# A change to a kernel

A Trainium2 kernel in raw Bass. Each change is traced through the code before it is run; then its result is given, and at the end why.

## The kernel

This version passes the check below. Parts that the changes do not touch are left out, as marked.

~~~python
from contextlib import ExitStack
import numpy as np
import concourse.bass as bass
from concourse import mybir
F32 = mybir.dt.float32
F16 = mybir.dt.float16
BF16 = mybir.dt.bfloat16
U32 = mybir.dt.uint32
I32 = mybir.dt.int32
ALU = mybir.AluOpType
ACT = mybir.ActivationFunctionType
AX_X = mybir.AxisListType.X
P = 128
# ... lines 14 to 23 left out
def hybrid_layer(nc, x, qkv, o_proj, gamma, beta, d_param, log_dt, a_real_log, a_imag, c_re, c_im,
                 gate_w, up_w, down_w, gate_scale, up_scale, down_scale, out):
    B, S, H = x.shape
    KEY = qkv.shape[1] // 3
    I = gate_w.shape[1]
    N = a_imag.shape[1]
    T = S // P
    C = H // P
    M = I // P
    K = B * T
# ... lines 34 to 36 left out
    with ctx:
        def sb(name, shape, dt=F32):
            return ctx.enter_context(nc.sbuf_tensor(name, shape, dt))
        def sem(name):
            return ctx.enter_context(nc.semaphore(name))
# ... lines 42 to 45 left out
        x3 = x_plus
        x4 = x_in
        normed = sb("normed", [P, K, H])
        h_rows = sb("h_rows", [P, T, H])
# ... lines 50 to 68 left out
        gate16 = sb("gate16", [P, C, I], F16)
        up16 = sb("up16", [P, C, I], F16)
        down_q = down_raw
        down16 = sb("down16", [P, M, H], BF16)
        largest = sb("largest", [P, 4])
        beyond = sb("beyond", [P, 4])
        down_scale_all = sb("down_scale_all", [P, H])
        ident = sb("ident", [P, P])
# ... lines 77 to 81 left out
        pos_half = sb("pos_half", [P, M])
# ... lines 83 to 85 left out
        scale_rows = sb("scale_rows", [2 * M, P])
        scales = sb("scales", [P, 2 * M])
        gate_scales, up_scales = scales[:, 0:M], scales[:, M:2 * M]
        stats = sb("stats", [P, 4, K, 6])
        mean_var = sb("mean_var", [P, 4, K, 2])
        var_eps = sb("var_eps", [P, 5, K])
        rstd = sb("rstd", [P, 5, K])
        one_rstd = sb("one_rstd", [P, K])
        std = sb("std", [P, K])
        mean_rstd = sb("mean_rstd", [P, 4, K])
        neg_mean_rstd = sb("neg_mean_rstd", [P, 4, K])
        neg_x_plus = sb("neg_x_plus", [P, K])
        bound = sb("bound", [P, 8, M])
        up_scales_fit = sb("up_scales_fit", [P, M])
        h_head = sb("h_head", [P, C, S], F16)
        h_tail = sb("h_tail", [P, C, S], F16)
        silu_table = sb("silu_table", [P, 1])
        gated = sb("gated", [P, 2, S])
        FUSED = 4
        fused = sb("fused", [P, FUSED, S])
        f_head = sb("f_head", [P, M, S], F16)
        f_tail = sb("f_tail", [P, M, S], F16)
# ... lines 108 to 112 left out
        taps_all = sb("taps_all", [P, 2, H])
        x_lag = sb("x_lag", [P, T, H])
        psum = ctx.enter_context(nc.psum_tensor("psum", [P, 8, 512], F32))
# ... lines 116 to 124 left out
        ident_ready, consts_ready = sem("ident_ready"), sem("consts_ready")
        params_turned, params_ready = sem("params_turned"), sem("params_ready")
        scales_turned, scales_ready = sem("scales_turned"), sem("scales_ready")
        dve_step = sem("dve_step")
# ... lines 129 to 135 stand in the diff
        wqk_made, wvo_made, wqk_ready, wvo_ready = sem("wqk_made"), sem("wvo_made"), sem("wqk_ready"), sem("wvo_ready")
        g_made, g_by_act, g_by_dve = sem("g_made"), sem("g_by_act"), sem("g_by_dve")
        v_made, v_by_act, v_by_dve = sem("v_made"), sem("v_by_act"), sem("v_by_dve")
        x_plus_ready = sem("x_plus_ready")
# ... lines 140 to 144 left out
        beyond_ready, beyond_summed, beyond_read = sem("beyond_ready"), sem("beyond_summed"), sem("beyond_read")
# ... lines 146 to 149 left out
        h_turned, h_head_ready, h_tail_ready = sem("h_turned"), sem("h_head_ready"), sem("h_tail_ready")
        gate_made, up_made, gated_ready = sem("gate_made"), sem("up_made"), sem("gated_ready")
        fused_ready, f_head_ready = sem("fused_ready"), sem("f_head_ready")
        f_tail_by_pool, f_tail_by_dve = sem("f_tail_by_pool"), sem("f_tail_by_dve")
# ... lines 154 to 161 stand in the diff
        BANK_V = [[2, 3], [4, 5]]
        BANK_S, BANK_PT, BANK_O = [6, 7], [2, 3], [0, 1]
        raws = (gate_raw, up_raw, down_raw)
        I_ALL = slice(0, C * I)
# ... lines 166 to 168 left out
        BANK_H, BANK_GATE, BANK_UP, BANK_DOWN = [4, 5], [6, 2], [7, 3], [0, 1]
        x_tiles = x.rearrange("b (t p) h -> p (b t) h", p=P)
        out_tiles = out.rearrange("b (t p) h -> p (b t) h", p=P)
        tile_of = [(b, t) for b in range(B) for t in range(T)]
        BANK_LAST = BANK_DOWN + BANK_H
        def down_columns(n, t):
            if n == 2 * B - 1:
                return psum[:, BANK_LAST[t], 0:H]
            return psum[:, BANK_DOWN[t // 2], H * (t % 2):H * (t % 2) + H]
        HALVES = (slice(0, S // 2), slice(S // 2, S))
        def parts_of(n, m):
            return enumerate(HALVES) if n == 2 * B - 1 and m == M - 1 else [(0, slice(0, S))]
        block = ctx.enter_context(nc.Block())
        @block.sync
        def _(sp):
# ... lines 184 to 205 left out
            sp.dma_start(down_scale_all[:], down_scale.partition_broadcast(P)).then_inc(down_scale_loaded, 16)
            def store(tiles):
                sp.dma_start(out_tiles[:, tiles, :], x4[:, tiles, :]).then_inc(out_stored, 16)
# ... lines 209 to 218 left out
        def _(pool):
            count = [0]
            def step(ins):
                count[0] += 1
                ins.then_inc(pool_step, 1)
                pool.wait_ge(pool_step, count[0])
            step(pool.memset(ident[:], 0.0))
            pool.affine_select(out=ident[:], in_=ident[:], compare_op=ALU.not_equal, fill=1.0, base=0,
                               pattern=[[-1, P]], channel_multiplier=1).then_inc(ident_ready, 1)
            step(pool.memset(neg_half[:], -0.5))
            def inverse_std(n, k, count=1, twice=False, negative_mean=False, with_std=False):
                pool.wait_ge(stats_ready[n], k + count)
                factor, eps = (1.0 + EPS, EPS * EPS) if twice else (1.0, EPS)
                mark(pool.tensor_scalar(var_eps[:, n, k:k + count], mean_var[:, n, k:k + count, 1], factor, eps, ALU.mult, ALU.add))
                if negative_mean:
                    mark(pool.tensor_scalar(mean_rstd[:, n, k:k + count], mean_var[:, n, k:k + count, 0], -1.0, 1.0,
                                            ALU.mult, ALU.mult))
                settle()
                power = pool.tensor_tensor(rstd[:, n, k:k + count], var_eps[:, n, k:k + count], neg_half[:, 0:count], ALU.pow)
                power.then_inc(rstd_ready[n], count)
# ... lines 239 to 249 stand in the diff
            def settle():
                pool.wait_ge(pool_step, count[0])
            at = lambda n: s4d[:, n, 0:HN]
            omega, cr, ci, decay = s4d_in[:, 1, :], s4d_in[:, 2, :], s4d_in[:, 3, :], at(7)
            def product(n, left, right, op=ALU.mult):
                mark(pool.tensor_tensor(at(n), left, right, op))
            def taps_begin():
# ... lines 257 to 262 left out
                mark(pool.tensor_scalar(at(18), at(17), 1.0, 1.0, ALU.add, ALU.mult))
# ... lines 264 to 270 left out
                product(21, at(20), at(17), ALU.add)
# ... lines 272 to 275 left out
                mark(pool.tensor_scalar(at(35), at(21), 1.0, 1.0, ALU.add, ALU.mult))
                settle()
            def taps_middle():
                product(25, at(25), at(24), ALU.subtract)
                product(26, at(23), at(26), ALU.add)
# ... lines 281 to 286 left out
                product(32, at(31), at(30), ALU.subtract)
                product(34, at(33), at(34), ALU.add)
# ... lines 289 to 295 left out
                product(37, at(35), at(36), ALU.add)
                settle()
            def taps_end():
                parts = [s4d[:, n, 0:HN].rearrange("p (c n) -> p c n", c=C) for n in (33, 37)]
                width = N
                while width > 1:
                    width //= 2
                    for part in parts:
                        mark(pool.tensor_tensor(part[:, :, 0:width], part[:, :, 0:width], part[:, :, width:2 * width], ALU.add))
# ... lines 305 to 309 left out
            def constants():
# ... lines 311 to 316 left out
                pool.tensor_copy(ident16[:], ident[:]).then_inc(consts_ready, 1)
            def x_plus_scales():
# ... lines 319 to 322 left out
                pool.tensor_scalar(neg_x_plus[:], mean_rstd[:, 0, :], -1.0, 1.0, ALU.mult,
                                   ALU.mult).then_inc(x_plus_scales_ready, 1)
            pieces = [slice(S * n, S * n + S) for n in range(C * I // S)]
            def round_weight(w, rounded, ready):
                pool.wait_ge(grid_ready, w + 1)
                for part in pieces:
                    mark(pool.tensor_tensor(lifted[w][:, part], flat(raws[w])[:, part], grid[w][:, part], ALU.add))
                settle()
                for part in pieces:
                    last = pool.tensor_tensor(flat(rounded)[:, part], lifted[w][:, part], grid[w][:, part], ALU.subtract)
                last.then_inc(ready, 1)
            def angle_squares():
# ... lines 335 to 338 left out
                pool.tensor_scalar(at(15), at(10), -1.0, 1.0, ALU.mult, ALU.add)
                mark(pool.tensor_scalar(at(14), at(10), 2.0, 1.0, ALU.mult, ALU.mult))
                settle()
                pool.tensor_tensor(at(28), at(27), at(28), ALU.add).then_inc(angle_ready, 1)
# ... lines 343 to 347 left out
            round_weight(0, gate16, gate_up_ready)
            angle_squares()
            round_weight(1, up16, gate_up_ready)
# ... lines 351 to 357 left out
            for m in range(M):
# ... lines 359 to 364 left out
            def tail(n, m):
                pool.wait_ge(f_head_ready, M * n + m + 1)
                pool.tensor_tensor(f_tail[:, m, :], fused[:, m % FUSED, :], f_head[:, m, :],
                                   ALU.subtract).then_inc(f_tail_by_pool, 1)
            def residual(n, new, old, tiles, ready):
                for k in tiles:
                    pool.wait_ge(down_read, K * n + k + 1)
                    pool.tensor_tensor(new[:, k, :], scaled_down[:, k, :], old[:, k, :], ALU.add).then_inc(ready, 1)
            def lag_tap(t):
                pool.wait_ge(taps_loaded, 1)
                pool.wait_ge(z2_ready, t + 1)
                pool.tensor_tensor(x_lag[:, t, :], normed[:, t, :], taps_all[:, 1, :], ALU.mult).then_inc(lag_ready, 1)
            for n in range(2 * B):
                first = T * (n - 1)
                if n in (1, 2):
# ... lines 380 to 392 stand in the diff
                    if n == 3:
                        pool.wait_ge(mean_back, T)
                        residual(1, x4, x3, range(T), x4_by_pool)
                    tail(n, POOL_TAILS[n][1])
                    tail(n, POOL_TAILS[n][2])
            pool.wait_ge(mean_back, T + 2)
            residual(1, x4, x3, (T, T + 2), x4_by_pool)
        @block.scalar
        def _(act):
# ... lines 402 to 404 left out
            def turned(w):
                act.wait_ge(w_turned_pe, w + 1)
                act.activation(w_turned[:, w, :, :].rearrange("p c n -> p (c n)"), psum[:, BANK_WT[w], :],
                               ACT.Copy).then_inc(q_v_turned, 1)
            def xn_half(half):
                act.wait_ge(params_ready, 1)
                act.wait_ge(z_turned, half + 1)
                act.activation(xn_cols[:, 0, 0, HALVES[half]], psum[:, BANK_Z[0][0], HALVES[half]], ACT.Identity,
                               scale=gammas[:, 0:1], bias=betas[:, 0:1]).then_inc(xn_by_act, 1)
            def xn_second():
                act.wait_ge(z_turned, 3)
                act.activation(xn_cols[:, 1, 0, :], psum[:, BANK_Z[1][0], :], ACT.Identity, scale=gammas[:, 0:1],
                               bias=betas[:, 0:1]).then_inc(xn_by_act, 1)
            def g_first_half():
                act.wait_ge(g_made, 1)
                act.activation(g_cols[:, 0, :, HALVES[0]], psum[:, BANK_G[0][0], :].rearrange("p (j s) -> p j s", j=C),
                               ACT.Copy, scale=float(KEY) ** -0.5).then_inc(g_by_act, 1)
            def g_part():
                act.wait_ge(g_made, 3)
                act.activation(g_cols[:, 1, 0, :], psum[:, BANK_G[1][0], :], ACT.Copy,
                               scale=float(KEY) ** -0.5).then_inc(g_by_act, 1)
            def v_part(b):
                act.wait_ge(v_made, 2 * b + 1)
                act.activation(v_rows[:, b, 0:2, :].rearrange("p t n -> p (t n)"), psum[:, BANK_V[b][0], :],
                               ACT.Copy).then_inc(v_by_act, 1)
# ... lines 430 to 442 left out
            act.activation(wqk[:].rearrange("p c n -> p (c n)"), psum[:, BANK_WQK, :], ACT.Copy).then_inc(wqk_ready, 1)
            act.wait_ge(wvo_made, 1)
            act.activation(wvo[:].rearrange("p c n -> p (c n)"), psum[:, BANK_WVO, :], ACT.Copy).then_inc(wvo_ready, 1)
# ... lines 446 to 449 left out
            for k in range(T, K):
                act.wait_ge(shift_ready[0], k - T + 1)
                act.activation(normed[:, k, :], x_in[:, k, :], ACT.Identity, scale=rstd[:, 0, k:k + 1],
                               bias=neg_mean_rstd[:, 0, k:k + 1]).then_inc(z_by_act, 1)
# ... lines 454 to 460 left out
            act.activation(scales[:], psum[:, BANK_SCALES, 0:2 * M], ACT.Copy).then_inc(scales_ready, 1)
# ... lines 462 to 468 left out
            def normalise(n, k, source):
                t = k % T
                act.wait_ge(shift_ready[n], k + 1)
                act.activation(h_rows[:, k % T, :], source[:, k, :], ACT.Identity, scale=rstd[:, n, k:k + 1],
                               bias=neg_mean_rstd[:, n, k:k + 1]).then_inc(h_ready[t // 2], 1)
            def exp_scores(k):
# ... lines 475 to 478 left out
                act.activation(probs[:, k % 2, 0:W], psum[:, BANK_S[k % 2], 0:W], ACT.Exp,
                               bias=neg_max[:, k:k + 1], accum_out=row_sum[:, k:k + 1]).then_inc(probs_ready, 1)
            def copy_probs(k):
                W = P * (k % T + 1)
                act.wait_ge(probs_turned, k + 1)
                if k >= 2:
# ... lines 485 to 494 stand in the diff
            g_part()
            square_weights(1)
            copy_probs(0)
            v_part(1)
            for k in range(T):
                add_norm(k)
            for k in range(2, K):
                exp_scores(k)
                copy_probs(k - 1)
                if k < 2 + T:
                    add_norm(k + 2)
                if k >= 6:
# ... lines 507 to 513 stand in the diff
                act.activation(gated[:, m % 2, :], psum[:, BANK_GATE[m % 2], :], ACT.Silu,
                               scale=gate_scales[:, m:m + 1]).then_inc(gated_ready, 1)
            def head(n, m):
                for part, cols in parts_of(n, m):
                    act.wait_ge(fused_ready, M * n + m + part + 1)
                    act.activation(f_head[:, m, cols], fused[:, m % FUSED, cols], ACT.Copy).then_inc(f_head_ready, 1)
            def copy_taps():
                act.wait_ge(taps_spread, 1)
                act.activation(taps_all[:].rearrange("p k h -> p (k h)"), psum[:, BANK_H[0], :],
                               ACT.Copy).then_inc(taps_loaded, 1)
            def z_rows(k):
                act.wait_ge(shift_ready[2], k + 1)
                act.activation(normed[:, k, :], x2[:, k, :], ACT.Identity, scale=rstd[:, 2, k:k + 1],
                               bias=neg_mean_rstd[:, 2, k:k + 1]).then_inc(z2_ready, 1)
            def put_mean_back(k):
                act.activation(x3[:, k, :], x3[:, k, :], ACT.Identity, scale=1.0,
                               bias=mean_var[:, 2, k, 0:1]).then_inc(mean_back, 1)
# ... lines 531 to 537 stand in the diff
                gate(n, 2)
                head(n, 1)
                if n == 0:
                    for k in (T, T + 1):
                        normalise(1, k, x1)
                if n in (1, 2):
# ... lines 544 to 549 stand in the diff
                if n in (1, 2):
                    z_rows(tiles[2])
                    z_rows(tiles[3])
                head(n, 2)
# ... lines 554 to 561 left out
                if n in (1, 2):
                    normalise(3, tiles[0], x3)
                    normalise(3, tiles[1], x3)
                if n == 0:
# ... lines 566 to 571 stand in the diff
                head(n, 5)
            act.wait_ge(x4_by_dve, 2)
            act.dma_start(out_tiles[:, K - 1, :], x4[:, K - 1, :]).then_inc(out_stored, 16)
        @block.vector
        def _(dve):
            count = [0]
            def step(ins):
                count[0] += 1
                ins.then_inc(dve_step, 1)
                dve.wait_ge(dve_step, count[0])
            def mark(ins):
                count[0] += 1
                ins.then_inc(dve_step, 1)
            def settle():
                dve.wait_ge(dve_step, count[0])
            def tile_stats(n, tiles, source):
                for k in tiles:
                    mark(dve.bn_stats(stats[:, n, k, :], source[:, k, :]))
                settle()
                for k in tiles:
                    dve.bn_aggr(mean_var[:, n, k, :], stats[:, n, k, :]).then_inc(stats_ready[n], 1)
            def normalise(tiles):
                for k in tiles:
                    dve.wait_ge(rstd_ready[0], k + 1)
                    dve.tensor_scalar(normed[:, k, :], x_in[:, k, :], mean_var[:, 0, k, 0:1], rstd[:, 0, k:k + 1],
                                      ALU.subtract, ALU.mult).then_inc(z_ready, 1)
# ... lines 598 to 600 left out
            def copy_k():
                dve.wait_ge(w_turned_pe, 2)
                dve.tensor_copy(w_turned[:, 1, :, :].rearrange("p c n -> p (c n)"),
                                psum[:, BANK_WT[1], :]).then_inc(k_turned, 1)
            def copy_params():
                dve.wait_ge(params_turned, 1)
                dve.tensor_copy(params[:], psum[:, BANK_PARAMS, 0:3 * C]).then_inc(params_ready, 1)
                dve.wait_ge(params_ready, 1)
            def xn_half(half):
                dve.wait_ge(z_turned, half + 1)
                dve.tensor_scalar(xn_cols[:, 0, 1, HALVES[half]], psum[:, BANK_Z[0][1], HALVES[half]], gammas[:, 1:2],
                                  betas[:, 1:2], ALU.mult, ALU.add).then_inc(xn_by_dve, 1)
            def xn_second():
                dve.wait_ge(z_turned, 4)
                dve.tensor_scalar(xn_cols[:, 1, 1, :], psum[:, BANK_Z[1][1], :], gammas[:, 1:2], betas[:, 1:2],
                                  ALU.mult, ALU.add).then_inc(xn_by_dve, 1)
            def g_second_half():
                dve.wait_ge(g_made, 2)
                dve.tensor_scalar(g_cols[:, 0, :, HALVES[1]], psum[:, BANK_G[0][1], :].rearrange("p (j s) -> p j s", j=C),
                                  float(KEY) ** -0.5, None, ALU.mult).then_inc(g_by_dve, 1)
            def g_chunk():
                dve.wait_ge(g_made, 4)
                dve.tensor_scalar(g_cols[:, 1, 1, :], psum[:, BANK_G[1][1], :], float(KEY) ** -0.5, None,
                                  ALU.mult).then_inc(g_by_dve, 1)
            def v_half(b):
                dve.wait_ge(v_made, 2 * b + 2)
                dve.tensor_copy(v_rows[:, b, 2:4, :].rearrange("p t n -> p (t n)"),
                                psum[:, BANK_V[b][1], :]).then_inc(v_by_dve, 1)
            W2 = HN + C
            st = lambda n, w=HN: s4d[:, n, 0:w]
            def exp_reduce():
                dve.wait_ge(a_loaded, 32)
                step(dve.tensor_scalar(st(0, W2), e_in[:], LOG2E, ROUND, ALU.mult, ALU.add))
                step(dve.tensor_scalar(st(0, W2), st(0, W2), -ROUND, None, ALU.add))
                step(dve.scalar_tensor_tensor(out=st(1, W2), in0=st(0, W2), scalar=-LN2_HI, in1=e_in[:], op0=ALU.mult, op1=ALU.add))
                step(dve.scalar_tensor_tensor(out=st(2, W2), in0=st(0, W2), scalar=-LN2_LO, in1=st(1, W2), op0=ALU.mult, op1=ALU.add))
                step(dve.tensor_scalar(st(4, W2), st(0, W2), -127.0, 128.0, ALU.max, ALU.min))
                dve.tensor_scalar(two_k[:], st(4, W2), 127.0, 2.0**23, ALU.add, ALU.mult).then_inc(tanh_in, 1)
            def exp_finish():
                dve.wait_ge(tanh_in, 1)
                dve.wait_ge(tanh_out, 1)
                step(dve.tensor_scalar(st(4, W2), st(3, W2), -1.0, 1.0, ALU.mult, ALU.add))
                step(dve.reciprocal(st(5, W2), st(4, W2)))
                step(dve.scalar_tensor_tensor(out=st(6, W2), in0=st(3, W2), scalar=1.0, in1=st(5, W2), op0=ALU.add, op1=ALU.mult))
                step(dve.tensor_tensor(st(7, W2), st(6, W2), two_k[:].bitcast(F32), ALU.mult))
# ... lines 646 to 653 left out
            def reduce_angle():
                step(dve.tensor_scalar(st(14), st(13), 1.0 / (2.0 * np.pi), ROUND, ALU.mult, ALU.add))
                step(dve.tensor_scalar(st(14), st(14), -ROUND, None, ALU.add))
                for part in TWO_PI:
                    step(dve.scalar_tensor_tensor(out=st(13), in0=st(14), scalar=-part, in1=st(13), op0=ALU.mult, op1=ALU.add))
# ... lines 659 to 669 left out
            halves = [slice(M * H // 2 * n, M * H // 2 * (n + 1)) for n in range(2)]
            def lift_down(half):
                dve.wait_ge(grid_ready, 3)
                part = halves[half]
                mark(dve.tensor_tensor(flat(down_raw)[:, part], flat(down_raw)[:, part], grid[2][:, part], ALU.add))
            def lower_down(half):
                settle()
                part = halves[half]
                dve.tensor_tensor(flat(down_q)[:, part], flat(down_raw)[:, part], grid[2][:, part],
                                  ALU.subtract).then_inc(down_rounded, 1)
            def largest_weight(w):
                rounded = (gate16, up16, down_q)[w]
                mark(dve.tensor_reduce(largest[:, w:w + 1], flat(rounded), AX_X, ALU.max, apply_absolute_value=True))
            def mark_beyond():
                settle()
                step(dve.tensor_reduce(largest[:, 3:4], largest[:, 0:3], AX_X, ALU.max))
                dve.tensor_scalar(beyond[:, 0:1], largest[:, 3:4], FP8_LARGEST, None, ALU.is_gt).then_inc(beyond_ready, 1)
            def void_beyond():
                dve.wait_ge(beyond_summed, 1)
                dve.tensor_scalar(beyond[:, 1:2], psum[:, BANK_H[0], 0:1], 0.0, 3e38, ALU.is_gt,
                                  ALU.mult).then_inc(beyond_read, 1)
# ... lines 691 to 697 stand in the diff
                dve.tensor_scalar(bound[:, 1, :], psum[:, BANK_NORMS, M:2 * M], 2.26, 5e-4, ALU.mult,
                                  ALU.add).then_inc(norms_read, 1)
            def bound_gate_up():
                dve.wait_ge(norms_read, 1)
# ... lines 702 to 708 left out
                                         op0=ALU.mult, op1=ALU.mult).then_inc(bound_squared, 1)
            def fit_powers():
                dve.wait_ge(bound_ready, 1)
                step(dve.tensor_scalar(bound[:, 5, :].bitcast(U32), bound[:, 4, :].bitcast(U32), 0x7F800000, None, ALU.bitwise_and))
# ... lines 713 to 723 stand in the diff
                                  negate=True).then_inc(max_ready, 1)
            def attention_out(k):
                dve.wait_ge(probs_ready, k + 1)
                step(dve.reciprocal(inv_sum[:, k:k + 1], row_sum[:, k:k + 1]))
                dve.wait_ge(attn_made, k + 1)
                dve.wait_ge(x_plus_ready, k + 1)
                dve.scalar_tensor_tensor(out=x1[:, k, :], in0=psum[:, BANK_O[k % 2], 0:H], scalar=inv_sum[:, k:k + 1],
                                         in1=x_plus[:, k, :], op0=ALU.mult, op1=ALU.add).then_inc(x1_ready, 1)
# ... lines 732 to 759 left out
            for k in range(2, K):
# ... lines 761 to 771 left out
                    lift_down(0)
                if k == 5:
                    lift_down(1)
                    lower_down(0)
# ... lines 776 to 782 stand in the diff
            dve.wait_ge(down_rounded, 2)
            def ffn_scale(j):
                k, t = j % K, j % T
                dve.wait_ge(down_made, j // 2 + 1 if j < 3 * T else 3 * T // 2 + j % T + 1)
                dve.tensor_tensor(scaled_down[:, k, :], down_columns(j // T, t), down_scale_all[:], ALU.mult).then_inc(down_read, 1)
            def x2_stats(tiles):
                dve.wait_ge(x2_ready, tiles[-1] + 1)
                tile_stats(2, tiles, x2)
            def x3_stats(tiles):
                dve.wait_ge(x3_ready, tiles[-1] + 1)
                tile_stats(3, tiles, x3)
            def convolve(tiles):
                dve.wait_ge(taps_loaded, 1)
                for k in tiles:
                    dve.wait_ge(std_ready, k + 1)
                    dve.wait_ge(z2_ready, k + 1)
                    ins = dve.scalar_tensor_tensor(out=x3[:, k, :], in0=taps_all[:, 0, :], scalar=std[:, k:k + 1],
                                                   in1=normed[:, k, :], op0=ALU.add, op1=ALU.mult)
                    if k < T:
                        ins.then_inc(x3_ready, 1)
                    else:
                        mark(ins)
                if tiles[0] < T:
# ... lines 806 to 819 stand in the diff
                                             op0=ALU.mult, op1=ALU.mult).then_inc(fused_ready, 1)
            def tail(n, m):
                for part, cols in parts_of(n, m):
                    dve.wait_ge(f_head_ready, M * n + m + part + 1)
                    dve.tensor_tensor(f_tail[:, m, cols], fused[:, m % FUSED, cols], f_head[:, m, cols],
# ... lines 825 to 842 stand in the diff
                    tail(n, 0)
                    convolve(first)
                    x3_stats(first)
# ... lines 846 to 854 stand in the diff
                    if n == 0 or m > 0:
# ... lines 856 to 861 stand in the diff
                        largest_weight(POOL_TAILS[0].index(m))
                if n == 0:
# ... lines 864 to 869 stand in the diff
            for t in (0, 1):
                ffn_scale(3 * T + t)
            add_x3(1)
            for t in (2, 3):
# ... lines 874 to 876 left out
        def _(pe):
            def column(bank, start, width):
                return psum[:, bank, start:start + width]
            pe.wait_ge(ident_ready, 1)
            def warm_up(times):
                for n in range(times):
                    pe.transpose(column(BANK_NORMS, 0, P), ident[:], ident[:])
            warm_up(WARM_UP)
            def turn_w(w):
                pe.wait_ge(qkv_loaded, 16)
                for kc in range(C):
                    for c in range(C):
                        last = pe.transpose(column(BANK_WT[w], kc * H + c * P, P),
                                            qkv_sb[:, c, w * KEY + kc * P:w * KEY + kc * P + P], ident[:])
                last.then_inc(w_turned_pe, 1)
            def fold(bank, left, right):
                for c in range(C):
                    for kc in range(C):
                        last = pe.matmul(column(bank, c * H, H), w_turned[:, left, kc, c * P:c * P + P], right(kc),
                                         start=(kc == 0), stop=(kc == C - 1))
                return last
            def turn_z():
                for t in range(T):
                    pe.wait_ge(z_by_act, t + 1)
                    for c in range(C):
                        turned = pe.transpose(column(BANK_Z[1][c], t * P, P), normed[:, T + t, c * P:c * P + P], ident[:])
                        if t == T - 1:
                            turned.then_inc(z_turned, 1)
            def turn_z_half(half):
                for t in (2 * half, 2 * half + 1):
                    pe.wait_ge(z_ready, t + 1)
                    for c in range(C):
                        last = pe.transpose(column(BANK_Z[0][c], t * P, P),
                                            normed[:, t, c * P:c * P + P], ident[:])
                last.then_inc(z_turned, 1)
            def columns_there(made):
                pe.wait_ge(xn_by_act, made)
                pe.wait_ge(xn_by_dve, made)
            def make_g_half(half):
                columns_there(half + 1)
                for j in range(C):
                    for c in range(C):
                        last = pe.matmul(column(BANK_G[0][half], j * (S // 2), S // 2), wqk[:, c, j * P:j * P + P],
                                         xn_cols[:, 0, c, HALVES[half]], start=(c == 0), stop=(c == C - 1))
                last.then_inc(g_made, 1)
            def make_g():
                for j in range(C):
                    for c in range(C):
                        last = pe.matmul(column(BANK_G[1][j], 0, S), wqk[:, c, j * P:j * P + P], xn_cols[:, 1, c, :],
                                         start=(c == 0), stop=(c == C - 1))
                    last.then_inc(g_made, 1)
            def make_v(b, tiles=range(T)):
                for t in tiles:
                    for c in range(C):
                        last = pe.matmul(column(BANK_V[b][t // 2], H * (t % 2), H), xn_cols[:, b, c, t * P:t * P + P],
                                         wvo[:, c, :], start=(c == 0), stop=(c == C - 1))
                    if t % 2:
                        last.then_inc(v_made, 1)
# ... lines 935 to 938 left out
            pe.transpose(column(BANK_PARAMS, 0, 3 * C), param_rows[:], ident[0:3 * C, 0:3 * C]).then_inc(params_turned, 1)
# ... lines 940 to 951 left out
            def scores(k):
# ... lines 953 to 964 left out
                for j in range(C):
                    pe.matmul(column(BANK_S[k % 2], 0, W), g_cols[:, b, j, i * P:i * P + P], xn_cols[:, b, j, 0:W],
                              start=(j == 0), stop=(j == C - 1))
                pe.matmul(column(BANK_S[k % 2], i * P, P), ident16[:], mask[:], start=False, stop=True,
                          skip_group_check=True).then_inc(scores_made, 1)
            def turn_probs(k):
# ... lines 971 to 976 left out
                for t in range(k % T + 1):
                    last = pe.transpose(column(BANK_PT[k % 2], t * P, P), probs[:, k % 2, t * P:t * P + P], ident[:])
                last.then_inc(probs_turned, 1)
            def attend(k):
# ... lines 981 to 987 left out
                for t in range(i + 1):
                    last = pe.matmul(column(BANK_O[k % 2], 0, H), probs_cols[:, k % 2, t * P:t * P + P],
                                     v_rows[:, b, t, :], start=(t == 0), stop=(t == i))
                last.then_inc(attn_made, 1)
            def channel_norms():
                pe.wait_ge(squares_ready, 2)
                pe.wait_ge(v_by_dve, 2)
                for w in range(2):
                    for m in range(M):
                        for c in range(C):
                            last = pe.matmul(column(BANK_NORMS, M * w + m, 1), square[w][:, c * I + m * P:c * I + m * P + P],
                                             ones16[:, 0:1], start=(c == 0), stop=(c == C - 1))
                last.then_inc(norms_made, 1)
# ... lines 1001 to 1012 stand in the diff
            make_g_half(1)
            turn_z()
            make_v(0, (2, 3))
            columns_there(3)
            pe.wait_ge(scales_loaded, 32)
            pe.transpose(column(BANK_SCALES, 0, 2 * M), scale_rows[:], ident[0:2 * M, 0:2 * M]).then_inc(scales_turned, 1)
# ... lines 1019 to 1029 left out
            turn_h(0, 0, first=True)
            turn_probs(K - 1)
            attend(K - 2)
            turn_h(0, 1, first=True)
            attend(K - 1)
            pe.wait_ge(gate_up_ready, 2)
            def gate_up(n, m):
                for w, banks, made, read in ((gate16, BANK_GATE, gate_made, gated_ready), (up16, BANK_UP, up_made, fused_ready)):
                    if m >= 2:
# ... lines 1039 to 1055 stand in the diff
                for t in tiles:
                    for part in (f_head, f_tail):
                        last = pe.matmul(down_columns(n, t), part[:, m, t * P:t * P + P], down16[:, m, :],
                                         start=(m == 0 and (t % 2 == 0 or n == 2 * B - 1) and part is f_head),
                                         stop=(m == M - 1 and part is f_tail), skip_group_check=True)
                    if m == M - 1 and (t % 2 or n == 2 * B - 1):
                        last.then_inc(down_made, 1)
            def spread_taps():
                pe.wait_ge(taps_ready, 1)
                for k in range(2):
                    for c in range(C):
                        last = pe.matmul(column(BANK_H[0], k * H + c * P, P), taps[:, k, c:c + 1].to_broadcast([P, P]),
# ... lines 1068 to 1076 stand in the diff
                        pe.wait_ge(beyond_ready, 1)
                        pe.matmul(column(BANK_H[0], 0, 1), ones[:], beyond[:, 0:1], start=True,
                                  stop=True).then_inc(beyond_summed, 1)
                    if m >= LAG:
                        down(n, m - LAG)
            for n in range(2 * B):
                ffn_pass(n)
                if n == 2 * B - 1:
                    break
                if n == 0:
# ... lines 1087 to 1092 stand in the diff
            down(2 * B - 1, M - 3)
            for t in range(T):
                for m in (M - 2, M - 1):
                    down(2 * B - 1, m, (t,))
# ... lines 1097 to 1116 left out
~~~

## The check

Each version is built for the chip and then run in the instruction-level simulator with its race detector on. The run must end, and the outputs must be finite and agree with the reference within bounds. A version can fail by a data race, a semaphore race, a deadlock, NaN or inf, wrong values, a read of memory that it has not written, or a refusal by the build. The simulator fills memory that was never written with NaN and refuses most reads of bytes that still belong to an earlier tile.

## Change 1, to the kernel above

~~~diff
--- before.py
+++ after.py
@@ -129,7 +129,9 @@
         stats_ready = [sem(f"stats_ready{n}") for n in range(4)]
         rstd_ready = [sem(f"rstd_ready{n}") for n in range(4)]
         shift_ready = [sem(f"shift_ready{n}") for n in range(4)]
+        means_voided = sem("means_voided")
         std_ready, z2_ready, mean_back = sem("std_ready"), sem("z2_ready"), sem("mean_back")
+        first_lag_ready = sem("first_lag_ready")
         z_ready, z_by_act, z_turned = sem("z_ready"), sem("z_by_act"), sem("z_turned")
         xn_by_act, xn_by_dve = sem("xn_by_act"), sem("xn_by_dve")
         w_turned_pe, q_v_turned, k_turned = sem("w_turned_pe"), sem("q_v_turned"), sem("k_turned")
@@ -154,8 +156,10 @@
         down_made, down_read = sem("down_made"), sem("down_read")
         x2_ready, x3_ready, lag_ready, x4_by_pool, x4_by_dve = sem("x2_ready"), sem("x3_ready"), sem("lag_ready"), sem("x4_by_pool"), sem("x4_by_dve")
         tanh_in, tanh_out, trig_in, trig_out, magnitude_ready, taps_ready = sem("tanh_in"), sem("tanh_out"), sem("trig_in"), sem("trig_out"), sem("magnitude_ready"), sem("taps_ready")
-        POOL_TAILS = [(1, 3, 4), (1, 2, 4), (1, 2, 4), (1, 3, 4)]
+        POOL_TAILS = [(1, 3, 4), (1, 4), (1, 2, 4), (1, 3, 4)]
         DVE_TAILS = [tuple(m for m in range(M) if m not in tiles) for tiles in POOL_TAILS]
+        def tail_count(tails, n, m):
+            return sum(len(tiles) for tiles in tails[:n]) + tails[n].index(m) + 1
         BANK_WT, BANK_WQK, BANK_WVO, BANK_PARAMS, BANK_SCALES, BANK_NORMS = [4, 5, 3], 2, 4, 7, 4, 5
         BANK_Z = [[0, 1], [4, 5]]
         BANK_G = [[5, 2], [0, 1]]
@@ -239,11 +243,11 @@
                 if not negative_mean:
                     return
                 pool.wait_ge(rstd_ready[n], k + count)
+                pool.tensor_tensor(neg_mean_rstd[:, n, k:k + count], mean_rstd[:, n, k:k + count],
+                                   rstd[:, n, k:k + count], ALU.mult).then_inc(shift_ready[n], count)
                 if with_std:
                     pool.tensor_tensor(std[:, k:k + count], var_eps[:, n, k:k + count], rstd[:, n, k:k + count],
                                        ALU.mult).then_inc(std_ready, count)
-                pool.tensor_tensor(neg_mean_rstd[:, n, k:k + count], mean_rstd[:, n, k:k + count],
-                                   rstd[:, n, k:k + count], ALU.mult).then_inc(shift_ready[n], count)
             def mark(ins):
                 count[0] += 1
                 ins.then_inc(pool_step, 1)
@@ -380,13 +384,17 @@
                     residual(0, x2, x1, range(first, first + T), x2_ready)
                     inverse_std(2, first, 2, negative_mean=True, with_std=True)
                     inverse_std(2, first + 2, 2, negative_mean=True, with_std=True)
+                    if n == 2:
+                        pool.wait_ge(x3_ready, first + 2)
                     tail(n, POOL_TAILS[n][0])
                     inverse_std(3, first, 2, negative_mean=True)
-                    tail(n, POOL_TAILS[n][1])
+                    if n == 2:
+                        pool.wait_ge(x3_ready, first + 4)
+                        tail(n, 2)
                     inverse_std(3, first + 2, 2, negative_mean=True)
-                    tail(n, POOL_TAILS[n][2])
+                    tail(n, 4)
                     if n == 1:
-                        for t in range(T):
+                        for t in range(1, T):
                             lag_tap(t)
                 else:
                     tail(n, POOL_TAILS[n][0])
@@ -485,10 +493,10 @@
                     act.wait_ge(attn_made, k - 1)
                 act.activation(probs_cols[:, k % 2, 0:W], psum[:, BANK_PT[k % 2], 0:W],
                                ACT.Copy).then_inc(probs_cols_ready, 1)
-            def copy_h(n):
-                for c in range(C):
-                    act.wait_ge(h_turned, C * n + c + 1)
-                    act.activation(h_head[:, c, :], psum[:, BANK_H[c], :], ACT.Copy).then_inc(h_head_ready, 1)
+            def copy_h(n, half):
+                act.wait_ge(h_turned, 2 * n + half + 1)
+                act.activation(h_head[:, :, HALVES[half]], psum[:, BANK_H[half], :].rearrange("p (c s) -> p c s", c=C),
+                               ACT.Copy).then_inc(h_head_ready, 1)
             square_weights(0)
             exp_scores(0)
             exp_scores(1)
@@ -507,7 +515,8 @@
                     normalise(1, 2 * (k - 6), x1)
                     normalise(1, 2 * (k - 6) + 1, x1)
             copy_probs(K - 1)
-            copy_h(0)
+            copy_h(0, 0)
+            copy_h(0, 1)
             act.activation(silu_table[:], params[:, 0:1], ACT.Silu)
             def gate(n, m):
                 act.wait_ge(gate_made, M * n + m + 1)
@@ -531,7 +540,7 @@
             for n in range(2 * B):
                 tiles = range(T * (n - 1), T * n)
                 if n >= 1:
-                    copy_h(n)
+                    copy_h(n, 1)
                 gate(n, 0)
                 gate(n, 1)
                 head(n, 0)
@@ -544,6 +553,7 @@
                     z_rows(tiles[0])
                     z_rows(tiles[1])
                 if n == 3:
+                    act.wait_ge(means_voided, 1)
                     for k in range(T):
                         put_mean_back(k)
                 gate(n, 3)
@@ -566,6 +576,8 @@
                     copy_taps()
                 gate(n, 5)
                 head(n, 4)
+                if n < 3:
+                    copy_h(n + 1, 0)
                 if n in (1, 2):
                     normalise(3, tiles[2], x3)
                     normalise(3, tiles[3], x3)
@@ -691,7 +703,7 @@
                 dve.wait_ge(beyond_read, 1)
                 step(dve.tensor_scalar(beyond[:, 2:3], beyond[:, 1:2], 3e38, None, ALU.mult))
                 step(dve.tensor_tensor(beyond[:, 3:4], beyond[:, 2:3], beyond[:, 2:3], ALU.subtract))
-                step(dve.tensor_scalar(down_scale_all[:], down_scale_all[:], beyond[:, 3:4], None, ALU.add))
+                dve.tensor_scalar(mean_var[:, 2, :, 0], mean_var[:, 2, :, 0], beyond[:, 3:4], None, ALU.add).then_inc(means_voided, 1)
             def read_norms():
                 dve.wait_ge(norms_made, 1)
                 mark(dve.tensor_scalar(bound[:, 0, :], psum[:, BANK_NORMS, 0:M], 2.26, 5e-4, ALU.mult, ALU.add))
@@ -713,11 +725,10 @@
                 step(dve.tensor_scalar(bound[:, 6, :], bound[:, 5, :], 2.0**-80, 2.0**-14, ALU.max, ALU.mult))
                 step(dve.reciprocal(bound[:, 7, :], bound[:, 6, :]))
                 dve.tensor_tensor(up_scales_fit[:], up_scales, bound[:, 7, :], ALU.mult).then_inc(fit_ready, 1)
-            def h_tails(n):
-                for c in range(C):
-                    dve.wait_ge(h_head_ready, C * n + c + 1)
-                    dve.tensor_tensor(h_tail[:, c, :], psum[:, BANK_H[c], :], h_head[:, c, :],
-                                      ALU.subtract).then_inc(h_tail_ready, 1)
+            def h_tails(n, half):
+                dve.wait_ge(h_head_ready, 2 * n + half + 1)
+                dve.tensor_tensor(h_tail[:, :, HALVES[half]], psum[:, BANK_H[half], :].rearrange("p (c s) -> p c s", c=C),
+                                  h_head[:, :, HALVES[half]], ALU.subtract).then_inc(h_tail_ready, 1)
             def row_max(k):
                 dve.wait_ge(scores_made, k + 1)
                 dve.tensor_reduce(neg_max[:, k:k + 1], psum[:, BANK_S[k % 2], 0:P * (k % T + 1)], AX_X, ALU.max,
@@ -776,7 +787,8 @@
                 if k == 6:
                     lower_down(1)
             attention_out(K - 2)
-            h_tails(0)
+            h_tails(0, 0)
+            h_tails(0, 1)
             attention_out(K - 1)
             dve.wait_ge(down_scale_loaded, 16)
             dve.wait_ge(gate_up_ready, 2)
@@ -806,14 +818,21 @@
                     return
                 settle()
                 for k in tiles:
-                    dve.wait_ge(lag_ready, k - T + 1)
-                    dve.tensor_tensor(x3[:, k, :], x3[:, k, :], x_lag[:, k - T, :], ALU.add).then_inc(x3_ready, 1)
+                    if k == T:
+                        dve.wait_ge(first_lag_ready, 1)
+                    else:
+                        dve.wait_ge(lag_ready, k - T)
+                    dve.scalar_tensor_tensor(out=x3[:, k, :], in0=x_lag[:, k - T, :], scalar=1.0, in1=x3[:, k, :],
+                                             op0=ALU.mult, op1=ALU.add).then_inc(x3_ready, 1)
+            def first_lag_tap():
+                dve.wait_ge(z2_ready, 1)
+                dve.tensor_tensor(x_lag[:, 0, :], normed[:, 0, :], taps_all[:, 1, :], ALU.mult).then_inc(first_lag_ready, 1)
             def fuse(n, m):
                 i = M * n + m
                 dve.wait_ge(gated_ready, i + 1)
                 dve.wait_ge(up_made, i + 1)
                 if m - FUSED in POOL_TAILS[n]:
-                    dve.wait_ge(f_tail_by_pool, M // 2 * n + POOL_TAILS[n].index(m - FUSED) + 1)
+                    dve.wait_ge(f_tail_by_pool, tail_count(POOL_TAILS, n, m - FUSED))
                 for _, cols in parts_of(n, m):
                     dve.scalar_tensor_tensor(out=fused[:, m % FUSED, cols], in0=psum[:, BANK_UP[m % 2], cols],
                                              scalar=up_scales_fit[:, m:m + 1], in1=gated[:, m % 2, cols],
@@ -825,18 +844,17 @@
                                       ALU.subtract).then_inc(f_tail_by_dve, 1)
             for n in range(2 * B):
                 if n >= 1:
-                    h_tails(n)
-                if n == 3:
-                    fuse(n, 0)
-                    void_beyond()
+                    h_tails(n, 1)
                 if n >= 1:
                     for j in range(T * (n - 1), T * n):
                         ffn_scale(j)
+                if n == 3:
+                    fuse(n, 0)
                 if n in (1, 2):
                     tiles = list(range(T * (n - 1), T * n))
                     first, second = tiles[:2], tiles[2:]
+                    x2_stats(first)
                     fuse(n, 0)
-                    x2_stats(first)
                     x2_stats(second)
                     fuse(n, 1)
                     fuse(n, 2)
@@ -846,9 +864,14 @@
                     fuse(n, 3)
                     convolve(second)
                     x3_stats(second)
+                    if n == 1:
+                        tail(n, 2)
                     fuse(n, 4)
                     tail(n, 3)
                     fuse(n, 5)
+                    if n == 1:
+                        first_lag_tap()
+                    h_tails(n + 1, 0)
                     tail(n, 5)
                     continue
                 for m in range(M):
@@ -856,6 +879,9 @@
                         fuse(n, m)
                     if n == 3 and m == 1:
                         tail(n, 0)
+                        void_beyond()
+                    if n == 0 and m == M - 1:
+                        h_tails(1, 0)
                     if m in DVE_TAILS[n] and (n == 0 or m > 0):
                         tail(n, m)
                     if n == 0 and m in POOL_TAILS[0]:
@@ -864,6 +890,7 @@
                     mark_beyond()
             def add_x3(t):
                 k = T + t
+                dve.wait_ge(means_voided, 1)
                 dve.wait_ge(down_read, K + k + 1)
                 dve.scalar_tensor_tensor(out=x4[:, k, :], in0=scaled_down[:, k, :], scalar=mean_var[:, 2, k, 0:1],
                                          in1=x3[:, k, :], op0=ALU.add, op1=ALU.add).then_inc(x4_by_dve, 1)
@@ -1001,12 +1028,11 @@
             def turn_h(n, half, first=False):
                 pe.wait_ge(h_ready[half], n * 2 + 2)
                 if not first:
-                    pe.wait_ge(h_tail_ready, n * C)
+                    pe.wait_ge(h_tail_ready, 2 * (n - 1) + half + 1)
                 for c in range(C):
                     for t in (2 * half, 2 * half + 1):
-                        last = pe.transpose(column(BANK_H[c], t * P, P), h_rows[:, t, c * P:c * P + P], ident[:])
-                    if half == 1:
-                        last.then_inc(h_turned, 1)
+                        last = pe.transpose(column(BANK_H[half], c * S // 2 + t % 2 * P, P), h_rows[:, t, c * P:c * P + P], ident[:])
+                last.then_inc(h_turned, 1)
             scores(0)
             scores(1)
             pe.wait_ge(v_by_act, 1)
@@ -1039,17 +1065,31 @@
                         pe.wait_ge(read, n * M + (m - 1))
                     for part, ready in ((h_head, h_head_ready), (h_tail, h_tail_ready)):
                         for c in range(C):
-                            if m == 0 and w is gate16:
-                                pe.wait_ge(ready, n * C + (c + 1))
+                            if m == 0 and w is gate16 and c == 0:
+                                pe.wait_ge(ready, 2 * n + 2)
                             last = pe.matmul(column(banks[m % 2], 0, S), w[:, c, m * P:m * P + P], part[:, c, :],
                                              start=(part is h_head and c == 0), stop=(part is h_tail and c == C - 1))
                     last.then_inc(made, 1)
+            def gate_up_half(n, m, half):
+                cols = HALVES[half]
+                if half == 0:
+                    pe.wait_ge(gated_ready, (n - 1) * M + (m + 5))
+                    pe.wait_ge(fused_ready, (n - 1) * M + (m + 5))
+                for part, ready in ((h_head, h_head_ready), (h_tail, h_tail_ready)):
+                    pe.wait_ge(ready, 2 * n + (half + 1))
+                    for w, banks, made in ((gate16, BANK_GATE, gate_made), (up16, BANK_UP, up_made)):
+                        for c in range(C):
+                            last = pe.matmul(column(banks[m % 2], cols.start, S // 2), w[:, c, m * P:m * P + P],
+                                             part[:, c, cols], start=(part is h_head and c == 0),
+                                             stop=(part is h_tail and c == C - 1), skip_group_check=True)
+                        if half == 1 and part is h_tail:
+                            last.then_inc(made, 1)
             def down(n, m, tiles=range(T)):
                 later = 1 if n == 2 * B - 1 and m == M - 1 and tiles[0] >= T // 2 else 0
                 if m in POOL_TAILS[n]:
-                    pe.wait_ge(f_tail_by_pool, n * (M // 2) + (POOL_TAILS[n].index(m) + 1))
+                    pe.wait_ge(f_tail_by_pool, tail_count(POOL_TAILS, n, m))
                 else:
-                    pe.wait_ge(f_tail_by_dve, n * (M // 2) + (DVE_TAILS[n].index(m) + 1 + later))
+                    pe.wait_ge(f_tail_by_dve, tail_count(DVE_TAILS, n, m) + later)
                 pe.wait_ge(down_ready, m + 1)
                 if n == 0 and m == 0:
                     pe.wait_ge(x1_ready, K)
@@ -1068,9 +1108,13 @@
                                          ident[:], start=True, stop=True)
                 last.then_inc(taps_spread, 1)
             LAG = 3
+            HALVED = [(), (), (), (0, 1)]
             def ffn_pass(n):
                 for m in range(M):
-                    gate_up(n, m)
+                    if m in HALVED[n]:
+                        gate_up_half(n, m, 1)
+                    else:
+                        gate_up(n, m)
                     if n == 0 and m == 4:
                         spread_taps()
                     if n == 3 and m == 0:
@@ -1087,6 +1131,8 @@
                     pe.wait_ge(taps_loaded, 1)
                 turn_h(n + 1, 0)
                 down(n, M - 3)
+                for m in HALVED[n + 1]:
+                    gate_up_half(n + 1, m, 0)
                 turn_h(n + 1, 1)
                 down(n, M - 2)
                 down(n, M - 1)
~~~

### Trace

1. Hunks in order.
- Semaphores `means_voided` and `first_lag_ready` are added.
- `POOL_TAILS[1]` shrinks to (1, 4), and `tail_count` computes running counts.
- Pool issues the `neg_mean_rstd` product before `std`.
- Pool gains `x3_ready` waits at n == 2, tail(1,2) leaves Pool, and `lag_tap` covers t = 1..3.
- `copy_h`, `h_tails` and `turn_h` work by column half, with one bank of `BANK_H = [4, 5]` per half.
- ScalarE waits on `means_voided` before `put_mean_back`, and issues `copy_h(n + 1, 0)` after `head(n, 4)`.
- `void_beyond` now alters `mean_var[:, 2, :, 0]` and runs after `tail(3, 0)`.
- `convolve` reads `x_lag` with a new wait split. `first_lag_tap` is new. `fuse(3, 0)` follows the scales, and `x2_stats(first)` precedes `fuse(n, 0)`.
- `add_x3` waits on `means_voided`.
- PE gains `gate_up_half` for n = 3, m = 0, 1.
- The down waits use `tail_count`.

2. Shapes: `BANK_LAST = BANK_DOWN + BANK_H` is indexed by t, and v_rows is split 0:2 and 2:4, so T = 4 and S = 512. The params use chunks 0 and 1, so C = 2 and H = 256. `normalise(1, 2 * (k - 6))` at k = 6, 7 gives K = 8 and B = 2. `gate(n, 5)` and `head(n, 5)` give M = 6. `turn_h` writes column `c * S // 2 + t % 2 * P`: 0, 128, 256, 384, exactly one bank. The rearrange "(c s)" gives c = 2, s = 256, matching `HALVES`.

3. Tail counts. DVE_TAILS = (0,2,5), (0,2,3,5), (0,3,5), (0,2,5). VectorE issues tails 0, 2, 3, 5 at n = 1, in that order. `tail_count(DVE_TAILS, 3, 0)` = 10 + 1 = 11. Pool totals are 3, 2, 3, 3. `fuse(1, 5)` waits for 3 + 1 = 4, which is tail(1,1). These agree with the increments.

4. Can the half scheme deadlock? At n = 2 PE runs gate_up(2,5), down(2,2), turn_h(3,0). The last needs `h_ready[0]` >= 8, met by normalise of tiles 4, 5 before gate(2,5), and `h_tail_ready` >= 5, met by h_tails(2,0). ScalarE then passes copy_h(3,0) on `h_turned` 7, and VectorE passes h_tails(3,0) on `h_head_ready` 7. PE's down(2,3) needs tail(2,3), issued before h_tails(3,0). At n = 0, turn_h(1,0) needs taps_loaded, issued by ScalarE before copy_h(1,0). Pool's wait `x3_ready` >= 8 before tail(2,2) needs convolve(second), which sits after fuse(2,3) and before fuse(2,4); up_made for (2,3) needs only fused_ready 14. No cycle appears.

5. Is `gate_up_half` sound in PSUM? At half 0, m = 0 it waits for gated_ready and fused_ready 17, m = 1 for 18: the last readers of banks 6, 7 and 2, 3. Half 1's `start=True` clears bits over the whole bank, but the Trainium skill's PSUM page says the data stays, and the half 0 group is finished. `made` is raised only at half 1, after down(2,5), so fuse(3,0) still follows Pool's tail(2,4) read of fused slot 0. This closes.

6. h_head and h_tail overwrites: copy_h(n+1, 0) waits for turn_h, which PE issues after gate_up(n,5); matmuls complete in program order per the TensorE page. The bank rewrite in turn_h waits on `2 * (n - 1) + half + 1`, the h_tails of that very half. spread_taps into bank 4 follows `wait_ge(ready, 2 * n + 2)` on both parts. This closes.

7. Lag tap: `first_lag_tap` writes x_lag[:, 0] after z2_ready 1; convolve at k = 4 waits on first_lag_ready, and k = 5..7 wait lag_ready 1..3, matching the three Pool taps. The std/shift swap leaves each semaphore with its own writer.

8. New reader of the voided means: ScalarE waits on `means_voided` before `put_mean_back`, and `add_x3` also waits. The producer runs after fuse(3,1) and tail(3,0), which needs head(3,0); ScalarE issues that before its wait. No hang.

9. Move of `void_beyond`. It reads `psum[:, BANK_H[0], 0:1]`, bank 4, column 0. PE writes it at n == 3, m == 0, after h_tail_ready 8, and raises `beyond_summed`; that side is ordered. Who overwrites bank 4 next? `down_columns(3, t)` returns `psum[:, BANK_LAST[t], 0:H]` with BANK_LAST = [0, 1, 4, 5], so t = 2 writes bank 4, columns 0:256. The first such write is down(3, 0), issued by PE at m = 3 (`LAG = 3`).

10. What does PE wait for before down(3, 0)? gate_up(3,3) waits gated_ready 20 (gate(3,1)) and fused_ready 20 (fuse(3,1)). `down` waits f_tail_by_dve 11, `down_ready` 1, and nothing on `beyond_read` or `means_voided`. The new VectorE order at m = 1 is fuse(3,1) raising fused_ready to 20, then tail(3,0) raising f_tail_by_dve to 11, then the bank 4 read. Every VectorE count that PE needs is thus raised before the read.

11. Could ScalarE carry the order? Its `means_voided` wait stands before gate(3,3), whose count is 22; PE asked only for 20, so no. Could Pool? down(3,0) uses the DVE branch, so no. The first to come behind the read is gate_up(3,4), with fused_ready 21 from fuse(3,2), and it is issued after down(3,0).

12. In the older order `void_beyond` preceded tail(3,0) in the VectorE queue, and its own wait on beyond_read made the read complete before that tail; the tail's count covered it. The move takes that away. On the clock the one-column read may come before four matmuls into banks 0 and 1 have run, so values may be right, but no semaphore says so. The PSUM page demands a guard by bank and quadrant between a TensorE write and a VectorE read.

13. Weighing: counts, halves, flags and new names hold; no deadlock was found. The unguarded pair is VectorE's read of bank 4 in `void_beyond` against PE's down(3, 0), t = 2, write, unordered on every schedule though the overlap itself is only possible. The race detector is expected to report it.

Verdict before the run: it fails with a data race (chance of passing: 10 in 100).

### Result

The version failed with a data race.

~~~text
PsumBankConflict: PSUM bank conflict (core 0): PE WRITE(psum) and the earlier DVE READ(psum) both use PSUM bank 4, partitions 0-31, and nothing orders them: the earlier instruction is DVE instruction #213 and engine PE is only synchronized with DVE instructions through #212.
Prior Instruction I-1095 : DVE TensorScalarPtr wait:S[beyond_summed]>=1 out=[dt.float32@beyond_set+1:[[4, 128], [1, 1]]] in=[dt.float32@psum_set+2048:[[4096, 128], [1, 1]], 0, 300000000000000000000000000000000000000] op0=AluOpType.is_gt reverse0=False op1=AluOpType.mult reverse1=False apply_transpose=False is_tensor_scalar_addr=False is_scalar_tensor_tensor=False is_tensor_tensor_scan=False negate_second_output=False  update:S[beyond_read]++1
Current Instruction I-1863 :  PE Matmult out=[dt.float32@psum_set+2048:[[4096, 128], [1, 256]]] in=[dt.bfloat16@down16_set:[[1536, 128], [1, 256]], dt.float16@f_head_set+256:[[3072, 128], [1, 128]]] start_tensor_calc=True stop_tensor_calc=False tile_size=(128, 128) tile_position=(0, 0) 
~~~

## Trying a fix

Steps 9 to 12 found this fault. DVE instruction #213 is the bank 4 read in `void_beyond`; PE's I-1863 is the first write of down(3, 0) for t = 2, ordered only through #212, `tail(3, 0)`. PE must wait for `beyond_read`, which keeps the later place.

~~~diff
--- before.py
+++ after.py
@@ -1094,4 +1094,6 @@
                 if n == 0 and m == 0:
                     pe.wait_ge(x1_ready, K)
+                if n == 2 * B - 1 and m == 0:
+                    pe.wait_ge(beyond_read, 1)
                 for t in tiles:
                     for part in (f_head, f_tail):
~~~

`beyond_read` is raised once, by the bank 4 read itself, so every write of down(3, 0) now follows it. The wait cannot close a cycle: the read needs `beyond_summed`, fuse(3, 1) and head(3, 0), and PE has issued gate_up(3, 3) and all that these need. The remaining risk is a second fault in the half-column passes or the tail counts that this conflict hid; the recount finds none. Chance of passing: 88 in 100.

The patched version passed the check.

The pass confirms that with `beyond_read` awaited the bank 4 conflict is gone and no second fault shows in the simulator; the patched version was not run on a chip. The patch cures the fault and keeps the whole change. The wait also holds the four matmuls into banks 0 and 1, an overlap that the bank 4 pair did not require giving up. Another cure is to put `void_beyond()` directly before `tail(n, 0)` at n == 3, m == 1. Its wait on `beyond_read` would then stand ahead of the tail's increment again. The call would stay behind the scales and fuse(3, 1), and only its place behind the tail would be given up.

## Why change 1 failed

The deciding rule is that a VectorE read and a TensorE write of one bank and quadrant must be ordered by a semaphore wait, direct or through other engines; it is in the message and in the Trainium skill's PSUM page. That page gives `PSUM_COLLISION` and wrong read data for an overlap, so a chip is exposed too, though an actual overlap is timing dependent. Before the change, the wait inside `void_beyond()` stood ahead of the tail's increment.

The trace in hindsight. The verdict before the run was right, and steps 9 to 12 decided it. The message settles the doubt of step 11, whether ScalarE or Pool could carry the order: PE knows DVE only through #212. The pass of the patched version also bears out, for the simulator, the deadlock, half-bank and lag-tap answers of steps 4 to 8. Step 2 inferred T, C, K and M from indices, since the input shapes are not printed; the bank offset 2048 and the 256 columns in the message fit bank 4 and H = 256.

To carry over. When a PSUM read is moved later on its engine, recount every wait that stands before the next write of that bank and quadrant by another engine. Check that one of them, directly or through a chain over other engines, can be met only once the read is done. An increment by an instruction before the read does not show that.
